# A change to a kernel

A Trainium2 kernel in raw Bass for eight cores. Each change is traced through the code before it is run; then its result is given, and at the end why.

## The inputs

From the reference program:

~~~python
kernel_name = 'mk_decoder_preln_d1_seqx_r8_2d7449'
~~~

The reference program's inputs, by name, type and shape, before any split over the cores:

~~~text
x: float32 [2, 256, 512]
ctx_4096: float32 [2, 512, 512]
L0_attn_norm_w: float32 [512]
L0_attn_in_proj_w: float32 [18560, 512]
L0_attn_conv_w: float32 [10240, 4]
L0_attn_conv_b: float32 [10240]
L0_attn_dt_bias: float32 [128]
L0_attn_A_log: float32 [128]
L0_attn_Dp: float32 [128]
L0_attn_gnorm_w: float32 [8192]
L0_attn_out_proj_w: float32 [512, 8192]
L0_xattn_x1_scale: float32 [1]
L0_xattn_x1_zp: float32 [1]
L0_xattn_x2_scale: float32 [1]
L0_xattn_x2_zp: float32 [1]
L0_ffn_W_up: float32 [512, 512]
L0_ffn_gate_w: float32 [4, 512]
L0_ffn_expert_bias: float32 [4]
L0_ffn_lora_A: float32 [4, 8, 512]
L0_ffn_lora_B: float32 [4, 512, 8]
~~~

## The kernel

This version passes the check below. Parts that the changes do not touch are left out, as marked.

~~~python
from contextlib import ExitStack
import numpy as np
import concourse.bass as bass
from concourse import mybir
P = 128
D_MODEL = 512
HALF = D_MODEL // 2
KT = D_MODEL // P
SEQS, SEQ = 2, 256
CORES = 8
OWN = SEQS * SEQ // CORES
WIN = SEQ
HIST = WIN - OWN
# ... lines 14 to 20 stand in the diff
HB = 8
HD = 64
DUO = 4 * HD
# ... lines 24 to 28 left out
QRAW = 5
TAPS = 4
CONVS = 2 + PAIRS
# ... lines 32 to 46 left out
class Steps:
    def __init__(self, sem, names):
        self.sem, self.names, self.made = sem, list(names), 0
    def did(self, ins, name):
        assert self.names[self.made] == name, (self.names[self.made], name)
        self.made += 1
# ... lines 53 to 60 stand in the diff
        top = [(nc.sbuf_base + 63) // 64 * 64]
        def put(name, shape, dt=F32, at=top):
            size = int(np.prod(shape[1:])) * (2 if dt == BF16 else 4)
            t = nc.alloc_sbuf_tensor_at(name, shape, dt, offset=at[0])
            at[0] += (size + 31) // 32 * 32
            return t
        ident = put("ident", [P, P])
        ident_bf = put("ident_bf", [P, P], BF16)
        pair = put("pair", [P, P])
        upper = put("upper", [P, P])
# ... lines 71 to 82 stand in the diff
        stats = put("stats", [P, 2, 6])
        mv = put("mv", [P, 2, 2])
        var_e = put("var_e", [P, 1])
        rstd_t = put("rstd_t", [P, 1])
        warm = put("warm", [P, 2])
# ... lines 88 to 92 left out
        dt_h = put("dt_h", [P, WIN])
        acs_h = put("acs_h", [P, WIN])
        f_tab = put("f_tab", [P, GROUPS, DUOS, 2, 4])
        acs_col = put("acs_col", [P, GROUPS, HB])
        dt_col = put("dt_col", [P, GROUPS, HB])
        eacs_col = put("eacs_col", [P, GROUPS, HB])
        early = [top[0]]
        xt = put("xt", [P, 2, D_MODEL])
# ... lines 101 to 110 stand in the diff
        fsrc = put("fsrc", [P, P + HIST])
        colsrc = put("colsrc", [P, 3, 2, OWN])
        ctx_raw = put("ctx_raw", [P, KT, D_MODEL], at=early)
        wup = put("wup", [P, KT, D_MODEL], at=early)
        acc = put("acc", [OWN, D_MODEL], at=early)
# ... lines 116 to 122 stand in the diff
        wo_raw = put("wo_raw", [P, QRAW, 2, D_MODEL])
        w_hi = put("w_hi", [P, WRING, D_MODEL], F32R)
# ... lines 125 to 171 left out
        assert top[0] <= nc.sbuf_usable_end, (top[0], nc.sbuf_usable_end)
        def bank(name):
            return stack.enter_context(nc.psum_tensor(name, [P, 512], F32))
# ... lines 175 to 185 stand in the diff
        gate_in = [sem(f"gate_in{i}") for i in range(QRAW)]
        wo_in = [sem(f"wo_in{i}") for i in range(QRAW)]
# ... lines 188 to 192 left out
        pool_pre = Steps(sem("pool_pre"), (
            "half", "zero_ident", "zero_ident_bf", "zero_pair", "ones_upper", "one_row", "ones_f0", "ones_f1",
            "zero_osum", "ident", "ident_bf", "pair0", "pair1", "pair2", "upper", "causal0", "causal1",
            "scale0", "scale1", "rstd", "residual"))
# ... lines 197 to 207 stand in the diff
        proj_made = sem("proj_made")
        tapped = sem("tapped")
# ... lines 210 to 251 left out
        def has(g):
            return 0 <= g < GROUPS
# ... lines 254 to 275 left out
        def _(sp):
            def load_bc(g):
                past(sp, proj_made, slot(g - 2, -1) + 1)
                sp.dma_start(bc_raw[:, g % 2], w_bc[g]).then_inc(bc_in[g % 2], 16)
            def load_hid(g, half):
                m = 2 * g + half
                before, part = divmod(m - HRAW, 2)
# ... lines 283 to 290 stand in the diff
                first = 0 if g == 0 else 4 * g + QRAW - 4
                for n in range(first, min(4 * (g + 1) + QRAW - 4, 4 * GROUPS)):
                    past(sp, out_made, n - QRAW + 1)
                    sp.dma_start(wo_raw[:, n % QRAW], w_out[n]).then_inc(wo_in[n % QRAW], 16)
            def load_rows(g):
                past(sp, diff_made, g - 1)
# ... lines 297 to 311 stand in the diff
            sp.dma_start(acs_rows.rearrange("b h t -> (b h) t"), acs_h[:, HIST:WIN]).then_inc(rows_out, 16)
            sp.wait_ge(rows_out, 16)
            load_rows(0)
            load_rows(1)
            for g in range(1, GROUPS + 1):
                if has(g):
                    load_gate(g)
# ... lines 319 to 326 left out
                if g == 1:
                    sp.wait_ge(*pool_pre.until("residual"))
                    sp.dma_start(ctx_raw[:], ctx_in).then_inc(ctx_loaded, 16)
                if g == 4:
                    for dst, src in ((wup, w_up), (wz, w_z), (lb, lora_b)):
                        sp.dma_start(dst[:], src).then_inc(ffn_in, 16)
            sp.wait_ge(*vec_tail.until("res"))
            for b in range(2):
                sp.dma_start(out[:, b * HALF:(b + 1) * HALF], res[b * OWN:(b + 1) * OWN]).then_inc(stored, 16)
            sp.wait_ge(stored, 32)
        @block.gpsimd
        def _(pool):
# ... lines 339 to 346 left out
            pool.wait_ge(*pool_pre.until("zero_osum"))
# ... lines 348 to 350 left out
            for n, base in enumerate((0, OWN, -OWN)):
                pool_pre.did(nc.gpsimd.affine_select(out=pair[:], in_=pair[:], compare_op=ALU.not_equal, fill=1.0,
                                                     base=base, pattern=[[-1, P]], channel_multiplier=1), f"pair{n}")
                pool.wait_ge(*pool_pre.until(f"pair{n}"))
            pool_pre.did(nc.gpsimd.affine_select(out=upper[:], in_=upper[:], compare_op=ALU.is_ge, fill=0.0, base=0,
                                                 pattern=[[1, P]], channel_multiplier=-1), "upper")
            pool.wait_ge(*pool_pre.until("upper"))
            for b in range(2):
                own = slice(b * OWN, (b + 1) * OWN)
                pool_pre.did(nc.gpsimd.tensor_copy(causal[own, :], upper[own, own]), f"causal{b}")
                pool.wait_ge(*pool_pre.until(f"causal{b}"))
            for b in range(2):
                pool.wait_ge(*vec_pre.until(f"ms{b}"))
                pool_pre.did(nc.gpsimd.tensor_tensor(rms[:, b:b + 1], ms_e[:, b:b + 1], half_f[:, 0:1], ALU.pow),
                             f"scale{b}")
            pool.wait_ge(*vec_pre.until("var"))
            pool_pre.did(nc.gpsimd.tensor_tensor(rstd_t[:], var_e[:], half_f[:, 0:1], ALU.pow), "rstd")
            def low_parts(k):
                for n in tiles_of(k):
                    pool.wait_ge(w_hi_made, n + 1)
                    nc.gpsimd.tensor_tensor(w_lo[:, n % WRING, :], raw_of(n)[0], w_hi[:, n % WRING, :].bitcast(F32),
# ... lines 372 to 378 stand in the diff
                                        acs_col[:, g, :].unsqueeze(2).to_broadcast([P, HB, OWN]), ALU.subtract
                                        ).then_inc(diff_made, 1)
# ... lines 381 to 383 left out
                nc.gpsimd.tensor_tensor(skip[:], pair[:, 0:OWN].unsqueeze(1).to_broadcast([P, HB, OWN]),
                                        d_all[:, g, :].unsqueeze(2).to_broadcast([P, HB, OWN]), ALU.mult
# ... lines 386 to 390 left out
            def skip_mixed(g):
                pool.wait_ge(dt_mixed, g + 1)
                pool.wait_ge(skip_made, g + 1)
                nc.gpsimd.tensor_tensor(mix[:], mix[:], skip[:], ALU.add).then_inc(mix_made, 1)
# ... lines 395 to 398 left out
            def residual():
# ... lines 400 to 403 left out
                pool.wait_ge(*pool_pre.until("residual"))
            low_parts(0)
            low_parts(1)
            def step(g, i, k):
# ... lines 408 to 419 left out
                if i == (2 if g else 3) and has(g):
                    own_differences(g)
            slots(step)
            pool.wait_ge(rstd_made, GROUPS)
            for n in range(2):
                pool.wait_ge(*vec_tail.until(f"var{n}"))
                pool_tail.did(nc.gpsimd.tensor_tensor(rstd2[:, n:n + 1], var2[:, n:n + 1], half_f[0:OWN, 0:1], ALU.pow),
# ... lines 427 to 439 stand in the diff
                    act.wait_ge(loaded, count)
                    if n >= WRING:
# ... lines 442 to 449 stand in the diff
                                                 scale=nw[:, k:k + 1]), f"hf{k}")
            act.wait_ge(*act_pre.until("hf1"))
            for j in range(2):
                if j:
# ... lines 454 to 464 stand in the diff
                past(act, silu_made, k - 1)
                if k == 0:
                    act.wait_ge(*act_pre.until("conv_half"))
                parts = ((0, 0, 0, WIN), (1, WIN + OWN, WIN, OWN)) if i == 0 else tuple(
                    (2 * i + t, t * WIN, t * WIN, WIN) for t in range(2))
                for c, at, to, n in parts:
                    ins = nc.scalar.activation(cacc[:, k % 2, to:to + n], src[:, at:at + n], ACT.Identity,
                                               bias=conv_all[:, g, c, TAPS:TAPS + 1],
                                               scale=conv_all[:, g, c, TAPS - 1:TAPS])
# ... lines 474 to 483 left out
            def decay(g):
                act.wait_ge(diff_made, g + 1)
                nc.scalar.activation(dec[:], dec[:], ACT.Relu, scale=-1.0).then_inc(fall_made, 1)
                act.wait_ge(fall_made, g + 1)
                nc.scalar.activation(dec[:], dec[:], ACT.Exp, scale=-1.0).then_inc(decay_made, 1)
            def tanh_gate(g):
                act.wait_ge(gate_projected, KT * (g + 1))
                past(act, gate_made, g)
                nc.scalar.activation(thg[:], ps_g[:], ACT.Tanh, scale=0.5).then_inc(gate_tanh, 1)
            def squares(g):
                act.wait_ge(yg_made, g + 1)
                past(act, ss_summed, g)
                nc.scalar.activation(ysq[:], yg[:], ACT.Square, accum_out=ssq[:]).then_inc(ssq_made, 1)
            def context_scaled(k):
# ... lines 498 to 500 left out
                nc.scalar.activation(ctx_raw[:, k], ctx_raw[:, k], ACT.Relu, scale=inv[:, 1:2], bias=cst[:, 3:4]
                                     ).then_inc(ctx_scaled, 1)
            def context_levels(k):
                act.wait_ge(ctx_rounded, k + 1)
                nc.scalar.activation(lvl2[:, k], ctx_raw[:, k], ACT.Identity, bias=unround[:, 0:1]
# ... lines 506 to 514 stand in the diff
                                                 bias=acs_h[:, HIST - 1:HIST]), "fex")
                own = acs_h[:, HIST:WIN].unsqueeze(1).to_broadcast([P, 2, OWN])
                act_pre.did(nc.scalar.activation(colsrc[:, 0], own, ACT.Copy), "acs_twice")
                act_pre.did(nc.scalar.activation(colsrc[:, 2], own, ACT.Exp), "eacs_twice")
# ... lines 519 to 528 stand in the diff
                        act.dma_start(d_all[b * OWN:(b + 1) * OWN], d_tab[b:b + 1].to_broadcast([OWN, GROUPS, HB])
                                      ).then_inc(late_tabs_in, 16)
                if k:
                    high_parts(k + 2)
                if i == 2 and has(g):
# ... lines 534 to 540 left out
                if has(g):
                    tanh_conv(i, k)
                if i == (4 if g == LAST else 3) and has(g):
                    tanh_gate(g)
                if i == 3 and has(g) and g:
                    decay(g)
                if k == SLOTS:
# ... lines 548 to 553 stand in the diff
            act.wait_ge(*vec_tail.until("aff2"))
            act_tail.did(nc.scalar.activation(n_t[:], ps_p[0][0:OWN, :], ACT.Identity, scale=aff[:, 0:1],
                                              bias=aff[:, 1:2]), "affine")
            act.wait_ge(*pe_tail.until("lvl1_turned"))
            act_tail.did(nc.scalar.copy(lvl1_t[:].rearrange("d k t -> d (k t)"),
# ... lines 559 to 562 left out
        def _(pe):
# ... lines 564 to 567 left out
            def keep_warm(bank, n):
                for _ in range(n):
                    nc.tensor.matmul(bank[:, 0:P], ident_bf[:], ident_bf[:], start=True, stop=True)
            pe.wait_ge(*pool_pre.until("ident_bf"))
            keep_warm(ps_g, FIRST_WARM_UP)
            pe.wait_ge(*pool_pre.until("ident"))
# ... lines 574 to 580 left out
            def project_split(dst, n):
                pe.wait_ge(w_lo_made, n + 1)
                for k in range(KT):
                    if n == 0:
                        pe.wait_ge(*act_pre.until(f"hhi{k // 2}"))
# ... lines 586 to 589 left out
            def project(g, i, k):
                dst = ps_p[k % 2]
                past(pe, silu_made, k - 1)
                if i == 0:
                    project_split(dst[:, 0:WIN], TILES * g)
                    pe.wait_ge(bc_in[g % 2], 16 * (g // 2 + 1))
                    for kk in range(KT):
                        ins = nc.tensor.matmul(dst[:, WIN:WIN + P], bc_raw[:, g % 2, 1, kk * P:(kk + 1) * P],
                                               h_f[:, kk, P:WIN], start=(kk == 0), stop=(kk == KT - 1))
                else:
                    for t, n in enumerate(tiles_of(k)):
# ... lines 601 to 606 stand in the diff
                for k in range(KT):
                    ins = nc.tensor.matmul(ps_o[:, 0:WIN], wdt[:, k * P:(k + 1) * P], h_f[:, k, :],
                                           start=(k == 0), stop=(k == KT - 1))
                pe_pre.did(ins, "dt")
            def turn_tables():
                pe.wait_ge(*vec_pre.until("f1"))
                pe.wait_ge(*act_pre.until("eacs_twice"))
                nc.tensor.transpose(ps_s[:, 0:P], fsrc[:, 0:P], ident[:])
                nc.tensor.transpose(ps_s[:, P:2 * P], fsrc[:, P:2 * P], ident[:])
                nc.tensor.transpose(ps_s[:, 2 * P:3 * P], fsrc[:, P + OWN:2 * P + OWN], ident[:])
                nc.tensor.transpose(ps_s[:, 3 * P:4 * P], colsrc[:, 0].rearrange("h b t -> h (b t)"), ident[:])
                for j in (1, 2):
                    ins = nc.tensor.transpose(ps_d[:, (j - 1) * P:j * P], colsrc[:, j].rearrange("h b t -> h (b t)"),
                                              ident[:])
                pe_pre.did(ins, "tables")
            def products_bc(g):
                past(pe, hcf_made, DUOS * (g - 1) + 3)
                pe.wait_ge(silu_made, slot(g, -1) + 1)
                dst = ps_t[BC % 2]
                for t in range(2):
                    nc.tensor.matmul(dst[:, t * OWN:(t + 1) * OWN], b_t[:, t * P:(t + 1) * P], c_t[:, g % 2, :],
# ... lines 628 to 632 left out
            def turn_duo(g, d, at):
# ... lines 634 to 645 left out
                for c in range(2):
                    for t in range(2):
                        ins = nc.tensor.transpose(ps_t[at % 2][:, (2 * c + t) * P:(2 * c + t + 1) * P],
                                                  hid[:, k % 2, t, c * P:(c + 1) * P], ident[:])
                ins.then_inc(turned, 1)
            def from_old(g, duos=(0, 1)):
# ... lines 652 to 657 stand in the diff
                    for b, part in enumerate(rows):
                        dst = ps_s[b * OWN:(b + 1) * OWN, at].rearrange("i (d c) -> i d c", c=DUO)
                        ins = nc.tensor.matmul(dst, cb_old[part, t, :],
# ... lines 661 to 664 left out
            def among_own(g, heads=range(HB)):
# ... lines 666 to 668 left out
                for h in heads:
                    for b in range(2):
                        own = slice(b * OWN, (b + 1) * OWN)
# ... lines 672 to 676 left out
            def project_gate(g):
                past(pe, gate_made, g)
                for k in range(KT):
                    n = KT * g + k
                    pe.wait_ge(gate_in[n % QRAW], 16 * (n // QRAW + 1))
                    for b in range(2):
                        ins = nc.tensor.matmul(ps_g[b * OWN:(b + 1) * OWN, :], h_f[:, k, HIST:WIN],
                                               gate_raw[:, n % QRAW, b * BLOCK:(b + 1) * BLOCK],
                                               start=(k == 0), stop=(k == KT - 1))
                    ins.then_inc(gate_projected, 1)
            def turn_y(g):
                pe.wait_ge(yg_made, g + 1)
                pe.wait_ge(hcf_made, DUOS * (g + 1) + (1 if has(g + 1) else 0))
# ... lines 690 to 692 left out
            def sum_squares(g):
                pe.wait_ge(ssq_made, g + 1)
                pe.wait_ge(ysum_made, g + 1)
                nc.tensor.matmul(ps_d[:, 0:1], pair[:], ssq[:], start=True, stop=True).then_inc(ss_summed, 1)
            def project_out(g, parts=range(4)):
                pe.wait_ge(yt_kept, g + 1)
                past(pe, out_added, g)
                for s in parts:
                    n = 4 * g + s
                    pe.wait_ge(wo_in[n % QRAW], 16 * (n // QRAW + 1))
# ... lines 703 to 713 left out
            def step(g, i, k):
# ... lines 715 to 719 left out
                if i == 0:
# ... lines 721 to 727 left out
                    if has(c):
                        turn_duo(c, 3, DUO3)
                if i == 1:
                    if has(c):
                        from_old(c, (1,) if c == LAST else (0, 1))
# ... lines 733 to 738 stand in the diff
                        keep_warm(ps_p[0], WARM_UP // 4)
                    if g == 0:
                        products_bc(g)
# ... lines 742 to 748 stand in the diff
                        turn_tables()
                    if has(g):
                        turn_duo(g, 1, DUO1)
                    if has(c):
                        turn_y(c)
                    if c == LAST:
                        keep_warm(ps_p[0], WARM_UP // 4)
# ... lines 756 to 766 left out
            pe.wait_ge(out_added, GROUPS)
# ... lines 768 to 811 left out
        def _(dve):
            def after(steps, name):
                dve.wait_ge(*steps.until(name))
            for b in range(2):
                dve.wait_ge(x_in[b], 16)
# ... lines 817 to 820 left out
                vec_pre.did(nc.vector.tensor_scalar(ms_e[:, b:b + 1], mv[:, b, 1:2], 1.0 + EPS, EPS * EPS, ALU.mult,
                                                    ALU.add), f"ms{b}")
            vec_pre.did(nc.vector.tensor_scalar_add(var_e[:], mv[:, 1, 1:2], EPS), "var")
            for b in range(2):
                after(pool_pre, f"scale{b}")
                vec_pre.did(nc.vector.tensor_scalar(hs[:, b, :], xt[:, b, :], mv[:, b, 0:1], rms[:, b:b + 1],
                                                    ALU.subtract, ALU.mult), f"hs{b}")
# ... lines 828 to 834 stand in the diff
                                                    nw[:, k:k + 1], None, ALU.mult), f"hf{k}")
            for j in range(2):
                after(act_pre, f"hhi{j}")
                kk = slice(2 * j, 2 * j + 2)
                vec_pre.did(nc.vector.tensor_tensor(h_lo[:, kk, :], h_f[:, kk, :], h_hi[:, kk, :].bitcast(F32),
                                                    ALU.subtract), f"hlo{j}")
            def conv(g, i, k):
                dve.wait_ge(tapped, k + 1)
                src = ps_p[k % 2]
                for j in range(1, TAPS):
                    for t in range(2):
# ... lines 846 to 848 left out
                        if i == 0 and t == 1:
                            dst = cacc[:, k % 2, WIN:WIN + OWN]
                            seen = src[:, WIN + OWN - j:WIN + P - j]
                        else:
                            dst = cacc[:, k % 2, t * WIN + j:(t + 1) * WIN]
                            seen = src[:, t * WIN:(t + 1) * WIN - j]
                        nc.vector.scalar_tensor_tensor(
                            out=dst, in0=seen, scalar=conv_all[:, g, c, TAPS - 1 - j:TAPS - j], in1=dst,
                            op0=ALU.mult, op1=ALU.add).then_inc(conved, 1)
# ... lines 858 to 893 left out
            def mix_cb(g):
                dve.wait_ge(decay_made, g + 1)
                dve.wait_ge(cb_made, g + 1)
                past(dve, ydiag_made, g)
                nc.vector.tensor_tensor(mix[:], dec[:], cb[:].unsqueeze(1).to_broadcast([P, HB, OWN]), ALU.mult
# ... lines 899 to 904 stand in the diff
                                        ).then_inc(yold_scaled, 1)
                dve.wait_ge(ydiag_made, g + 1)
                dve.wait_ge(yold_scaled, g + 1)
                nc.vector.tensor_tensor(y_sum[:], ps_d[:], y_old[:], ALU.add).then_inc(ysum_made, 1)
# ... lines 909 to 913 left out
            def keep_y(g):
# ... lines 915 to 918 left out
                nc.vector.tensor_tensor(
                    y_t[:].rearrange("c s b i -> c (s b) i"), ps_t[YT % 2][:].rearrange("c (s i) -> c s i", s=8),
                    gn_all[:, g, :].unsqueeze(2).to_broadcast([P, 8, OWN]), ALU.mult).then_inc(yt_kept, 1)
# ... lines 922 to 931 left out
            def add_out(g):
# ... lines 933 to 936 left out
                else:
                    after(pool_pre, "residual")
# ... lines 939 to 976 stand in the diff
                    vec_pre.did(nc.vector.tensor_tensor_scan(acs_h[:, t], one_row[:, 0:t.stop - t.start], ac_h[:, t],
                                                             0.0, ALU.mult, ALU.add), name)
            def factors():
                vec_pre.did(nc.vector.tensor_copy(colsrc[:, 1], dt_h[:, HIST:WIN].unsqueeze(1).to_broadcast(
                    [P, 2, OWN])), "dt_twice")
                after(act_pre, "fex")
                vec_pre.did(nc.vector.tensor_tensor(fsrc[:, 0:P], fex[:, 0:P], dt_h[:, 0:P], ALU.mult), "f0")
                after(pool_pre, "ones_f1")
                vec_pre.did(nc.vector.tensor_tensor(fsrc[:, P + OWN:P + 2 * OWN], fex[:, P:HIST], dt_h[:, P:HIST],
                                                    ALU.mult), "f1")
            def tables():
                after(pe_pre, "tables")
                turned_f = [ps_s[:, j * P:(j + 1) * P].rearrange("t (g d h) -> t g d h", d=DUOS, h=4) for j in range(3)]
                vec_pre.did(nc.vector.tensor_copy(f_tab[:, :, :, 0, :], turned_f[0]), "tab_f0")
                for b in range(2):
# ... lines 992 to 1005 stand in the diff
                scales.did(nc.vector.reciprocal(inv[:, 1:2], cst[:, 2:3]), "inv1")
                scales.did(nc.vector.tensor_scalar(shift[:, 0:1], cst[:, 1:2], -1.0, MID, ALU.mult, ALU.add), "shift0")
                scales.did(nc.vector.tensor_scalar(shift[:, 1:2], cst[:, 3:4], -1.0, MID, ALU.mult, ALU.add), "shift1")
# ... lines 1009 to 1029 left out
            def step(g, i, k):
# ... lines 1031 to 1037 left out
                if i == 4:
# ... lines 1039 to 1042 left out
                    elif has(g):
                        silu_gate(g)
                    if has(c) and c < LAST:
                        keep_y(c)
                    if g == LAST:
# ... lines 1048 to 1058 stand in the diff
                    if has(c):
                        keep_hid(c, 3, DUO3)
# ... lines 1061 to 1131 left out
            tail(nc.vector.tensor_reduce(lmax[:], hit[:], AX_X, ALU.max), "first")
# ... lines 1133 to 1142 left out
def kernel(**inputs):
# ... lines 1144 to 1151 left out
    w_hid = stationary(w[d_inner:2 * d_inner]).reshape(2 * GROUPS, 4, P, D_MODEL).transpose(0, 2, 1, 3)
    w_b = stationary(w[2 * d_inner:2 * d_inner + GROUPS * P])
    w_c = stationary(w[2 * d_inner + GROUPS * P:2 * d_inner + 2 * GROUPS * P])
    w_gate = w[:d_inner].reshape(GROUPS, GCH, KT, P).transpose(0, 2, 3, 1).reshape(GROUPS * KT, P, GCH)
    w_out = a["L0_attn_out_proj_w"].T.reshape(GROUPS, 2, 4, P, D_MODEL).transpose(0, 2, 3, 1, 4)
    conv = np.concatenate([a["L0_attn_conv_w"], a["L0_attn_conv_b"][:, None]], axis=1)
    hid_c = conv[:d_inner].reshape(GROUPS, PAIRS, P, TAPS + 1)
    bc_c = conv[d_inner:].reshape(2, GROUPS, 1, P, TAPS + 1)
    shared = {
        "w_hid": w_hid,
# ... lines 1162 to 1173 stand in the diff
            KT, P, NZ).transpose(1, 0, 2),
        "lora_b": a["L0_ffn_lora_B"].transpose(0, 2, 1).reshape(LORA, D_MODEL),
        "consts": np.concatenate([a["L0_xattn_x1_scale"], a["L0_xattn_x1_zp"], a["L0_xattn_x2_scale"],
                                  a["L0_xattn_x2_zp"], a["L0_ffn_expert_bias"]]).reshape(1, 8),
    }
    shared = {name: np.ascontiguousarray(value) for name, value in shared.items()}
    own_inputs = []
    for core in range(CORES):
        seq, part = divmod(core, SEQ // OWN)
        before = HIST - part * OWN
        window = np.zeros((WIN, D_MODEL), a["x"].dtype)
        window[before:] = a["x"][seq, :WIN - before]
        live = np.ones((1, WIN), np.float32)
# ... lines 1187 to 1194 stand in the diff
        value = own_inputs[0].get(name, shared.get(name))
        args.append(nc.dram_tensor("in_" + name, value.shape, F32, kind="ExternalInput").ap())
    acs_rows = nc.dram_tensor("acs_rows", (2 * GROUPS, HB, OWN), F32, kind="Internal").ap()
    out = nc.dram_tensor("out", (OWN, D_MODEL), F32, kind="ExternalOutput").ap()
    decoder_program(nc, *args, acs_rows, out)
# ... lines 1200 to 1202 left out
~~~

## The check

Each version is built for the chip and then run in the instruction-level simulator with its race detector on. The run must end, and the outputs must be finite and agree with the reference within bounds. A version can fail by a data race, a semaphore race, a deadlock, NaN or inf, wrong values, a read of memory that it has not written, or a refusal by the build. The simulator fills memory that was never written with NaN and refuses most reads of bytes that still belong to an earlier tile.

## Change 1, to the kernel above

~~~diff
--- before.py
+++ after.py
@@ -14,7 +14,8 @@
 GROUPS = 8
 LAST = GROUPS - 1
 WARM_UP = 44
-FIRST_WARM_UP = 56
+FIRST_WARM_UP = 40
+SECOND_WARM_UP = 12
 GCH = 1024
 PAIRS = GCH // P
 BLOCK = GCH // 2
@@ -53,8 +54,7 @@
         ins.then_inc(self.sem, 1)
     def until(self, name):
         return self.sem, self.names.index(name) + 1
-def decoder_program(nc, x_win, live_in, w_hid, w_bc, w_gate, w_dt, conv_tab, d_tab, gn_tab, nw_tab, dtb_tab,
-                    alog_tab, w_out, ctx_in, w_up, w_z, lora_b, consts, acs_rows, out):
+def decoder_program(nc, x_win, live_in, w_hid, w_bc, w_gate, w_dt, small_tab, d_tab, gn_tab, w_out, ctx_in, w_up, w_z, lora_b, consts, acs_rows, out):
     with ExitStack() as stack:
         def sem(name):
             return stack.enter_context(nc.semaphore(name))
@@ -71,12 +71,13 @@
         causal = put("causal", [P, OWN])
         half_f = put("half_f", [P, 2])
         one_row = put("one_row", [P, HIST])
-        nw = put("nw", [P, KT])
-        dtb = put("dtb", [P, 1])
-        alog = put("alog", [P, 1])
+        small = put("small", [P, KT + 2 + GROUPS * CONVS * (TAPS + 1)])
+        nw, dtb, alog = small[:, 0:KT], small[:, KT:KT + 1], small[:, KT + 1:KT + 2]
+        conv_flat = small[:, KT + 2:]
+        conv_all = conv_flat.rearrange("p (g c t) -> p g c t", g=GROUPS, c=CONVS)
+        exp_a = put("exp_a", [P, 1])
         neg_a = put("neg_a", [P, 1])
-        live = put("live", [P, WIN])
-        conv_all = put("conv_all", [P, GROUPS, CONVS, TAPS + 1])
+        live_row = put("live_row", [1, WIN])
         gn_all = put("gn_all", [P, GROUPS, PAIRS])
         d_all = put("d_all", [P, GROUPS, HB])
         cst = put("cst", [P, 8])
@@ -101,10 +102,8 @@
         ln = put("ln", [P, 2, D_MODEL])
         hs = put("hs", [P, 2, D_MODEL])
         wdt = put("wdt", [P, D_MODEL])
-        dtx = put("dtx", [P, WIN])
         dt_abs = put("dt_abs", [P, WIN])
-        ex = put("ex", [P, WIN])
-        zz = put("zz", [P, 2, WIN])
+        recip = put("recip", [P, WIN])
         poly = put("poly", [P, WIN])
         ac_h = put("ac_h", [P, WIN])
         fex = put("fex", [P, HIST])
@@ -116,7 +115,7 @@
         n_t = put("n_t", [OWN, D_MODEL], at=early)
         col = put("col", [OWN, D_MODEL], at=early)
         nrm = put("nrm", [OWN, D_MODEL], at=early)
-        assert early[0] <= top[0]
+        top[0] = max(top[0], early[0])
         bc_raw = put("bc_raw", [P, 2, 2, D_MODEL])
         hid_raw = put("hid_raw", [P, HRAW, 4, D_MODEL])
         gate_raw = put("gate_raw", [P, QRAW, GCH])
@@ -175,11 +174,12 @@
         ps_p = [bank("ps_p0"), bank("ps_p1")]
         ps_t = [bank("ps_t0"), bank("ps_t1")]
         ps_g, ps_s, ps_d, ps_o = bank("ps_g"), bank("ps_s"), bank("ps_d"), bank("ps_o")
+        dtx, live = ps_o[:, 0:WIN], ps_o[:, WIN:2 * WIN]
+        ex, zsq, z = ps_s[:, 0:WIN], ps_s[:, WIN:2 * WIN], ps_d[:, 0:WIN]
         x_in = [sem(f"x_in{b}") for b in range(2)]
-        nw_in = sem("nw_in")
-        conv_in = sem("conv_in")
+        small_in = sem("small_in")
+        live_row_in = sem("live_row_in")
         wdt_in = sem("wdt_in")
-        dt_tabs_in = sem("dt_tabs_in")
         late_tabs_in = sem("late_tabs_in")
         bc_in = [sem(f"bc_in{i}") for i in range(2)]
         hid_in = [sem(f"hid_in{i}") for i in range(HRAW)]
@@ -197,11 +197,11 @@
         vec_pre = Steps(sem("vec_pre"), (
             "stats0", "aggr0", "ms0", "stats1", "aggr1", "ms1", "var", "hs0", "hs1", "ln1",
             "hf2", "hf3", "hlo0", "hlo1",
-            "neg_a", "dtx", "ex2", "recip", "z", "zsq", "p13", "p11", "p9", "p7", "p5", "p3", "log1p", "softplus",
-            "dt", "ac", "acs_old", "acs_own", "dt_twice", "f0", "f1", "tab_f0", "tab_f1", "tab_f2",
-            "tab_c0", "tab_c1", "tab_c2", "tab_c3", "tab_c4", "tab_c5"))
+            "ex2", "recip", "z", "p11", "p9", "p7", "p5", "p3", "log1p", "softplus",
+            "dt", "ac", "acs_old", "acs_own", "dt_twice", "f0", "f1", "tab_f0", "tab_f1", "tab_f2"))
         act_pre = Steps(sem("act_pre"), (
-            "warm", "hf0", "hf1", "hhi0", "hhi1", "conv_half", "exp_a", "abs", "ex", "fex", "acs_twice", "eacs_twice"))
+            "warm", "conv_half", "exp_a", "neg_a", "hf0", "hf1", "hhi0", "hhi1", "abs", "ex", "dtx", "zsq", "p13",
+            "fex", "acs_twice", "eacs_twice", "tab_c0", "tab_c1", "tab_c2", "tab_c3", "tab_c4", "tab_c5"))
         pe_pre = Steps(sem("pe_pre"), ("turn_h0", "turn_h1", "dt", "tables"))
         w_hi_made = sem("w_hi_made")
         w_lo_made = sem("w_lo_made")
@@ -283,8 +283,10 @@
                 past(sp, w_lo_made, TILES * before + 1 + 4 * (part + 1))
                 sp.dma_start(hid_raw[:, m % HRAW], w_hid[m]).then_inc(hid_in[m % HRAW], 16)
             def load_gate(g):
-                first = 0 if g == 0 else KT * g + QRAW - KT
-                for n in range(first, min(KT * (g + 1) + QRAW - KT, KT * GROUPS)):
+                first = KT * g + QRAW - KT
+                gate_blocks(first, min(first + KT, KT * GROUPS))
+            def gate_blocks(first, end):
+                for n in range(first, end):
                     past(sp, gate_projected, n - QRAW + 1)
                     sp.dma_start(gate_raw[:, n % QRAW], w_gate[n]).then_inc(gate_in[n % QRAW], 16)
             def load_wo(g):
@@ -297,15 +299,15 @@
                 for b in range(2):
                     src = acs_rows[2 * g + b:2 * g + b + 1].to_broadcast([OWN, HB, OWN])
                     sp.dma_start(rows[b * OWN:(b + 1) * OWN, g % 2], src).then_inc(rows_in[g % 2], 16)
-            for b in range(2):
-                sp.dma_start(xt[:, b], x_win[b * P:(b + 1) * P]).then_inc(x_in[b], 16)
+            sp.dma_start(xt[:, 0], x_win[0:P]).then_inc(x_in[0], 16)
+            sp.dma_start(wdt[:], w_dt).then_inc(wdt_in, 16)
             load_bc(0)
-            sp.dma_start(wdt[:], w_dt).then_inc(wdt_in, 16)
             load_hid(0, 0)
+            gate_blocks(0, KT)
             load_hid(0, 1)
-            load_gate(0)
             load_bc(1)
             load_hid(1, 0)
+            gate_blocks(KT, QRAW)
             load_wo(0)
             load_hid(1, 1)
             sp.wait_ge(*vec_pre.until("acs_own"))
@@ -372,7 +374,7 @@
                                             ALU.subtract).then_inc(w_lo_made, 1)
             def own_differences(g):
                 if g == 0:
-                    pool.wait_ge(*vec_pre.until("tab_c5"))
+                    pool.wait_ge(*act_pre.until("tab_c5"))
                 pool.wait_ge(rows_in[g % 2], 32 * (g // 2 + 1))
                 past(pool, cb_mixed, g)
                 nc.gpsimd.tensor_tensor(dec[:], rows[:, g % 2],
@@ -427,13 +429,11 @@
                               f"rstd{n}")
         @block.scalar
         def _(act):
-            act.dma_start(nw[:], nw_tab).then_inc(nw_in, 16)
-            act.dma_start(live[:], live_in.to_broadcast([P, WIN])).then_inc(dt_tabs_in, 16)
+            act.dma_start(xt[:, 1], x_win[P:2 * P]).then_inc(x_in[1], 16)
+            act.dma_start(small[:], small_tab).then_inc(small_in, 16)
+            act.dma_start(live_row[:], live_in).then_inc(live_row_in, 16)
             act.wait_ge(*pool_pre.until("half"))
             act_pre.did(nc.scalar.activation(warm[:], half_f[:], ACT.Exp), "warm")
-            act.dma_start(conv_all[:], conv_tab).then_inc(conv_in, 16)
-            for dst, src in ((dtb, dtb_tab), (alog, alog_tab)):
-                act.dma_start(dst[:], src).then_inc(dt_tabs_in, 16)
             def high_parts(k):
                 for n in tiles_of(k):
                     raw, loaded, count = raw_of(n)
@@ -442,8 +442,11 @@
                         g, t = divmod(n - WRING, TILES)
                         act.wait_ge(proj_made, slot(g, -1 if t == 0 else (t - 1) // 2) + 1)
                     nc.scalar.activation(w_hi[:, n % WRING, :], raw, ACT.Copy).then_inc(w_hi_made, 1)
-            high_parts(0)
-            act.wait_ge(nw_in, 16)
+            act.wait_ge(small_in, 16)
+            act_pre.did(nc.scalar.activation(conv_flat, conv_flat, ACT.Copy, scale=0.5), "conv_half")
+            act_pre.did(nc.scalar.activation(exp_a[:], alog, ACT.Exp), "exp_a")
+            act.wait_ge(*act_pre.until("exp_a"))
+            act_pre.did(nc.scalar.activation(neg_a[:], exp_a[:], ACT.Copy, scale=-1.0), "neg_a")
             act.wait_ge(*pe_pre.until("turn_h0"))
             for k in range(2):
                 act_pre.did(nc.scalar.activation(h_f[:, k, :], ps_t[0][:, k * WIN:(k + 1) * WIN], ACT.Copy,
@@ -454,11 +457,7 @@
                     act.wait_ge(*vec_pre.until("hf3"))
                 act_pre.did(nc.scalar.activation(h_hi[:, 2 * j:2 * j + 2, :], h_f[:, 2 * j:2 * j + 2, :], ACT.Copy),
                             f"hhi{j}")
-            high_parts(1)
-            act.wait_ge(conv_in, 16)
-            act_pre.did(nc.scalar.activation(conv_all[:], conv_all[:], ACT.Copy, scale=0.5), "conv_half")
-            act.wait_ge(dt_tabs_in, 16 * 3)
-            act_pre.did(nc.scalar.activation(neg_a[:], alog[:], ACT.Exp), "exp_a")
+            high_parts(0)
             def tap(g, i, k):
                 src = ps_p[k % 2]
                 act.wait_ge(proj_made, k + 1)
@@ -506,9 +505,25 @@
                                      ).then_inc(lvl2_made, 1)
             def step_sizes():
                 act.wait_ge(*pe_pre.until("dt"))
-                act_pre.did(nc.scalar.activation(dt_abs[:], ps_o[:, 0:WIN], ACT.Abs, bias=dtb[:, 0:1]), "abs")
+                act_pre.did(nc.scalar.activation(dt_abs[:], ps_o[:, 0:WIN], ACT.Abs, bias=dtb), "abs")
                 act.wait_ge(*act_pre.until("abs"))
-                act_pre.did(nc.scalar.activation(ex[:], dt_abs[:], ACT.Exp, scale=-1.0), "ex")
+                act_pre.did(nc.scalar.activation(ex, dt_abs[:], ACT.Exp, scale=-1.0), "ex")
+                high_parts(1)
+                act_pre.did(nc.scalar.activation(dtx, ps_o[:, 0:WIN], ACT.Relu, bias=dtb), "dtx")
+            def step_squares():
+                act.wait_ge(*vec_pre.until("z"))
+                act_pre.did(nc.scalar.activation(zsq, z, ACT.Square), "zsq")
+                act.wait_ge(*act_pre.until("zsq"))
+                act_pre.did(nc.scalar.activation(poly[:], zsq, ACT.Copy, scale=1.0 / 13), "p13")
+            def own_columns():
+                act.wait_ge(*pe_pre.until("tables"))
+                for j, (tab, src) in enumerate(((acs_col, ps_s[:, 3 * P:4 * P]), (dt_col, ps_d[:, 0:P]),
+                                                (eacs_col, ps_d[:, P:2 * P]))):
+                    for b in range(2):
+                        own = slice(b * OWN, (b + 1) * OWN)
+                        act_pre.did(nc.scalar.copy(
+                            tab[own], src[own, :].rearrange("t (g b h) -> t g b h", b=2, h=HB)[:, :, b, :]),
+                            f"tab_c{2 * j + b}")
             def factors():
                 act.wait_ge(*vec_pre.until("acs_own"))
                 act_pre.did(nc.scalar.activation(fex[:], acs_h[:, 0:HIST], ACT.Exp, scale=-1.0,
@@ -519,10 +534,11 @@
             def step(g, i, k):
                 if k == 0:
                     step_sizes()
-                    high_parts(2)
                 if has(g):
                     tap(g, i, k)
                 if k == 0:
+                    step_squares()
+                    high_parts(2)
                     for dst, src in ((gn_all, gn_tab), (cst, consts.to_broadcast([P, 8]))):
                         act.dma_start(dst[:], src).then_inc(late_tabs_in, 16)
                     for b in range(2):
@@ -548,6 +564,8 @@
                     decay(0)
                 if k == 2:
                     factors()
+                if k == 3:
+                    own_columns()
             slots(step)
             act.wait_ge(*vec_tail.until("stats0"))
             act_tail.did(nc.scalar.copy(acc[:], ps_p[0][0:OWN, :]), "acc")
@@ -601,6 +619,10 @@
                         ins = project_split(dst[:, t * WIN:(t + 1) * WIN], n)
                 ins.then_inc(proj_made, 1)
             def project_steps():
+                keep_warm(ps_g, SECOND_WARM_UP)
+                pe.wait_ge(live_row_in, 16)
+                pe.wait_ge(*pool_pre.until("one_row"))
+                nc.tensor.matmul(live, one_row[0:1, 0:P], live_row[:], start=True, stop=True)
                 pe.wait_ge(wdt_in, 16)
                 pe.wait_ge(*act_pre.until("hf1"))
                 pe.wait_ge(*vec_pre.until("hf3"))
@@ -652,6 +674,8 @@
                 pe.wait_ge(cb_old_made, g + 1)
                 pe.wait_ge(hcf_made, DUOS * g + 2 + duos[-1] + 1)
                 past(pe, yold_scaled, g)
+                if g == 0:
+                    pe.wait_ge(*act_pre.until("tab_c5"))
                 n = len(duos) * DUO
                 at = slice(duos[0] * DUO, duos[0] * DUO + n)
                 for t, rows in ((0, (slice(0, P),) * 2), (1, (slice(OWN, P), slice(0, OWN)))):
@@ -733,6 +757,8 @@
                         among_own(c, range(HB // 2, HB) if c == LAST else range(HB))
                     if has(g) and g:
                         products_bc(g)
+                if k == 1:
+                    project_gate(g)
                 if i == 2:
                     if c == LAST:
                         column_sums()
@@ -742,7 +768,7 @@
                     elif has(g):
                         turn_duo(g, 0, DUO0)
                 if i == 3:
-                    if has(g):
+                    if has(g) and g:
                         project_gate(g)
                     if g == 0:
                         turn_duo(g, 0, DUO0)
@@ -828,7 +854,7 @@
             after(pool_pre, "rstd")
             vec_pre.did(nc.vector.tensor_scalar(ln[OWN:P, 1, :], xt[OWN:P, 1, :], mv[OWN:P, 1, 0:1], rstd_t[OWN:P, :],
                                                 ALU.subtract, ALU.mult), "ln1")
-            dve.wait_ge(nw_in, 16)
+            dve.wait_ge(small_in, 16)
             after(pe_pre, "turn_h1")
             for k in (2, 3):
                 vec_pre.did(nc.vector.tensor_scalar(h_f[:, k, :], ps_t[1][:, (k - 2) * WIN:(k - 1) * WIN],
@@ -899,6 +925,8 @@
                                         ).then_inc(cb_mixed, 1)
             def outputs(g):
                 dve.wait_ge(yold_made, g + 1)
+                if g == 0:
+                    after(act_pre, "tab_c5")
                 nc.vector.tensor_tensor(y_old[:].rearrange("i (h p) -> i h p", h=HB),
                                         ps_s[:].rearrange("i (h p) -> i h p", h=HB),
                                         eacs_col[:, g, :].unsqueeze(2).to_broadcast([P, HB, HD]), ALU.mult
@@ -939,38 +967,30 @@
                 nc.vector.scalar_tensor_tensor(out=osum[:], in0=ps_o[:], scalar=rstd_g[:, 0:1], in1=osum[:],
                                                op0=ALU.mult, op1=ALU.add).then_inc(out_added, 1)
             def softplus_start():
-                after(act_pre, "exp_a")
-                dve.wait_ge(dt_tabs_in, 16 * 3)
-                vec_pre.did(nc.vector.tensor_scalar_mul(neg_a[:], neg_a[:], -1.0), "neg_a")
-                after(act_pre, "abs")
-                vec_pre.did(nc.vector.tensor_scalar(dtx[:], ps_o[:, 0:WIN], dtb[:, 0:1], 0.0, ALU.add, ALU.max), "dtx")
                 after(act_pre, "ex")
-                vec_pre.did(nc.vector.tensor_scalar_add(poly[:], ex[:], 2.0), "ex2")
+                vec_pre.did(nc.vector.tensor_scalar_add(poly[:], ex, 2.0), "ex2")
                 after(vec_pre, "ex2")
-                vec_pre.did(nc.vector.reciprocal(zz[:, 1, :], poly[:]), "recip")
+                vec_pre.did(nc.vector.reciprocal(recip[:], poly[:]), "recip")
                 after(vec_pre, "recip")
-                vec_pre.did(nc.vector.tensor_tensor(zz[:, 0, :], ex[:], zz[:, 1, :], ALU.mult), "z")
-                after(vec_pre, "z")
-                vec_pre.did(nc.vector.tensor_tensor(zz[:, 1, :], zz[:, 0, :], zz[:, 0, :], ALU.mult), "zsq")
+                vec_pre.did(nc.vector.tensor_tensor(z, ex, recip[:], ALU.mult), "z")
             def softplus_log():
-                after(vec_pre, "zsq")
-                vec_pre.did(nc.vector.tensor_scalar_mul(poly[:], zz[:, 1, :], 1.0 / 13), "p13")
-                last = "p13"
+                after(act_pre, "p13")
                 for c in (11, 9, 7, 5, 3):
-                    after(vec_pre, last)
-                    last = f"p{c}"
-                    vec_pre.did(nc.vector.scalar_tensor_tensor(out=poly[:], in0=poly[:], scalar=1.0 / c,
-                                                               in1=zz[:, 1, :], op0=ALU.add, op1=ALU.mult), last)
-                after(vec_pre, last)
-                vec_pre.did(nc.vector.scalar_tensor_tensor(out=poly[:], in0=poly[:], scalar=1.0, in1=zz[:, 0, :],
+                    vec_pre.did(nc.vector.scalar_tensor_tensor(out=poly[:], in0=poly[:], scalar=1.0 / c, in1=zsq,
+                                                               op0=ALU.add, op1=ALU.mult), f"p{c}")
+                    after(vec_pre, f"p{c}")
+                vec_pre.did(nc.vector.scalar_tensor_tensor(out=poly[:], in0=poly[:], scalar=1.0, in1=z,
                                                            op0=ALU.add, op1=ALU.mult), "log1p")
-            def softplus_end():
+            def softplus_dt():
                 after(vec_pre, "log1p")
-                vec_pre.did(nc.vector.scalar_tensor_tensor(out=dt_h[:], in0=poly[:], scalar=2.0, in1=dtx[:],
+                after(act_pre, "dtx")
+                vec_pre.did(nc.vector.scalar_tensor_tensor(out=dt_h[:], in0=poly[:], scalar=2.0, in1=dtx,
                                                            op0=ALU.mult, op1=ALU.add), "softplus")
                 after(vec_pre, "softplus")
-                vec_pre.did(nc.vector.tensor_tensor(dt_h[:], dt_h[:], live[:], ALU.mult), "dt")
+                vec_pre.did(nc.vector.tensor_tensor(dt_h[:], dt_h[:], live, ALU.mult), "dt")
+            def softplus_sums():
                 after(vec_pre, "dt")
+                after(act_pre, "neg_a")
                 vec_pre.did(nc.vector.tensor_scalar(ac_h[:], dt_h[:], neg_a[:, 0:1], None, ALU.mult), "ac")
                 after(vec_pre, "ac")
                 for t, name in ((slice(0, HIST), "acs_old"), (slice(HIST, WIN), "acs_own")):
@@ -992,14 +1012,7 @@
                     duos = slice(2 * b, 2 * b + 2)
                     vec_pre.did(nc.vector.tensor_copy(f_tab[:, :, duos, 1, :], turned_f[1 + b][:, :, duos, :]),
                                 f"tab_f{b + 1}")
-                for j, (tab, src) in enumerate(((acs_col, ps_s[:, 3 * P:4 * P]), (dt_col, ps_d[:, 0:P]),
-                                                (eacs_col, ps_d[:, P:2 * P]))):
-                    for b in range(2):
-                        own = slice(b * OWN, (b + 1) * OWN)
-                        vec_pre.did(nc.vector.tensor_copy(
-                            tab[own], src[own, :].rearrange("t (g b h) -> t g b h", b=2, h=HB)[:, :, b, :]),
-                            f"tab_c{2 * j + b}")
-                after(vec_pre, "tab_c5")
+                after(vec_pre, "tab_f2")
             def quant_scales():
                 dve.wait_ge(late_tabs_in, 16 * 4)
                 scales.did(nc.vector.reciprocal(inv[:, 0:1], cst[:, 0:1]), "inv0")
@@ -1048,11 +1061,13 @@
                         keep_squares(c)
                 if has(g):
                     conv(g, i, k)
+                if k == 0:
+                    softplus_log()
                 if k == 1:
-                    softplus_log()
+                    softplus_dt()
                 if k == 2:
+                    softplus_sums()
                     keep_cb(g)
-                    softplus_end()
                 if i == 0:
                     if has(g - 2) and g - 2 != LAST - 1:
                         keep_squares(g - 2)
@@ -1162,12 +1177,11 @@
         "w_bc": np.stack([w_b, w_c], axis=2),
         "w_gate": w_gate,
         "w_dt": stationary(w[2 * d_inner + 2 * GROUPS * P:])[0],
-        "conv_tab": np.concatenate([bc_c[0], bc_c[1], hid_c], axis=1).transpose(2, 0, 1, 3),
+        "small_tab": np.concatenate([
+            a["L0_attn_norm_w"].reshape(KT, P).T, a["L0_attn_dt_bias"].reshape(P, 1), a["L0_attn_A_log"].reshape(P, 1),
+            np.concatenate([bc_c[0], bc_c[1], hid_c], axis=1).transpose(2, 0, 1, 3).reshape(P, -1)], axis=1),
         "d_tab": a["L0_attn_Dp"].reshape(GROUPS, 2, HB).transpose(1, 0, 2),
         "gn_tab": a["L0_attn_gnorm_w"].reshape(GROUPS, 2, 4, P).transpose(3, 0, 2, 1).reshape(P, GROUPS, PAIRS),
-        "nw_tab": a["L0_attn_norm_w"].reshape(KT, P).T,
-        "dtb_tab": a["L0_attn_dt_bias"].reshape(P, 1),
-        "alog_tab": a["L0_attn_A_log"].reshape(P, 1),
         "w_out": w_out.reshape(4 * GROUPS, P, 2, D_MODEL),
         "w_up": a["L0_ffn_W_up"].T.reshape(KT, P, D_MODEL).transpose(1, 0, 2),
         "w_z": np.concatenate([a["L0_ffn_lora_A"].reshape(LORA, D_MODEL), a["L0_ffn_gate_w"]]).T.reshape(
@@ -1187,8 +1201,8 @@
         live[:, :before] = 0.0
         ctx = np.ascontiguousarray(a["ctx_4096"][seq].reshape(KT, P, D_MODEL).transpose(1, 0, 2))
         own_inputs.append({"x_win": window, "live": live, "ctx": ctx})
-    order = ("x_win", "live", "w_hid", "w_bc", "w_gate", "w_dt", "conv_tab", "d_tab", "gn_tab", "nw_tab", "dtb_tab",
-             "alog_tab", "w_out", "ctx", "w_up", "w_z", "lora_b", "consts")
+    order = ("x_win", "live", "w_hid", "w_bc", "w_gate", "w_dt", "small_tab", "d_tab", "gn_tab", "w_out",
+             "ctx", "w_up", "w_z", "lora_b", "consts")
     nc = bacc.Bacc("TRN2", target_bir_lowering=False, num_devices=1)
     args = []
     for name in order:
~~~

### Trace

1. Hunks in order.
 - Constants: FIRST_WARM_UP 56→40, new SECOND_WARM_UP 12.
 - Signature: six small tables become `small_tab`.
 - SBUF: `small` holds nw, dtb, alog and conv; `exp_a` and `live_row` [1, WIN] are new; dtx, ex and zz leave SBUF; `recip` is new; `top[0] = max(top[0], early[0])`.
 - PSUM: dtx and live in `ps_o`, ex and zsq in `ps_s`, z in `ps_d`.
 - Semaphores: `small_in` and `live_row_in` replace nw_in, conv_in and dt_tabs_in. Step names move from vec_pre to act_pre.
 - SP: load order changes, with `gate_blocks`.
 - Pool: own_differences waits on act_pre tab_c5.
 - ACT: early loads, conv_half/exp_a/neg_a earlier, high_parts moved, dtx/zsq/p13 and `own_columns` added.
 - PE: live matmul, tab_c5 wait in from_old, project_gate(0) at k == 1.
 - DVE: softplus split over k = 0, 1, 2; six table copies leave `tables`.
 - Host: `small_tab` packed.

2. Packed table. KT = 4, GROUPS = 8, CONVS = 2 + 8 = 10, TAPS + 1 = 5, so the width is 6 + 400 = 406. The host concatenates 4 + 1 + 1 + 400 columns in the same order, and conv flattens as (g, c, t), matching the rearrange. `conv_half` scales only columns 6 onward, so nw, dtb and alog keep their values. ACT and DVE both wait `small_in` 16 before their first read. The taps wait conv_half at k == 0, and DVE conv follows `tapped`. Contents and order agree.

3. Early region. It loses dtx 1 KiB, ex 1 KiB and zz 2 KiB, and gains recip 1 KiB. The tail buffers at `early` may now run past the old top. Could bc_raw then overlap nrm? The `max` line pushes top beyond them. ctx_raw is 8 KiB over xt and ln, as before, and is loaded after "residual". wup comes at g == 4, long after hs, wdt, dt_abs and recip are dead. No overlap arises.

4. Step name order. ACT emits warm, conv_half, exp_a, neg_a, hf0, hf1, hhi0, hhi1, abs, ex, dtx, zsq, p13, then fex, acs_twice, eacs_twice at k = 2 and tab_c0..5 at k = 3. The tuple has this order. DVE emits ex2, recip, z, p11..p3, log1p (k = 0), softplus, dt (k = 1), ac, acs_old, acs_own (k = 2). This also matches, so no assertion fires on the printed lines.

5. live in `ps_o`. The matmul has K = 1, `one_row[0:1, 0:P]` against `live_row[:]`, output [128, 256] at columns 256..511, after waits on `live_row_in` and "one_row". The dt matmul then issues start=True in the same bank. Does that destroy live? The Trainium skill's PSUM page says first_mm clears bits over the bank, not data. Live was a finished single matmul, so its data stays. The next printed writer of ps_o, project_out, waits yt_kept, which comes from DVE much later.

6. Operands. z: in0 ex in PSUM, in1 recip in SBUF. p11: poly SBUF, zsq PSUM. log1p: poly, z. softplus: poly, dtx. dt: dt_h, live. Each DVE instruction has one PSUM input. The PSUM outputs are fp32, legal for ACT and DVE.

7. Softplus handover. ACT writes ex to ps_s; DVE waits "ex", reads it, writes poly, recip, then z to ps_d. ACT waits "z" before Square reads ps_d and writes ps_s, then waits zsq before p13 overwrites poly. DVE's reads of poly finished before z. DVE waits p13 before p11 and each p(c) before the next. ACT touches neither ps_s nor ps_d again before k = 3. dtx in ps_o follows the wait on "abs", and DVE waits "dtx". turn_tables overwrites ps_s and ps_d only after "f1", which follows this whole DVE chain. Each pair is ordered.

8. Deadlock. ACT k = 0: step_sizes needs pe "dt"; high_parts(1) needs raw loads that precede any long SP wait; tap(0) needs projection 0, which needs tile 0 from high_parts(0), now after hhi1. step_squares needs z, which needs only ex. DVE's conv(0) needs tapped 1, before step_squares. project_gate(0) at k = 1 needs gate blocks 0..3, issued before hid(0, 1) with nonpositive past values. Block 4 follows, and g = 1 starts at 4 + 1 = 5, so none is skipped or repeated. turn_tables at i == 3 needs eacs_twice from ACT k = 2, so own_columns at k = 3 does not wait on itself. The printed waits show no cycle.

9. own_columns against `tables`. Before, DVE made all nine copies. Now DVE does `after(pe_pre, "tables")` and reads `ps_s[:, j * P:(j + 1) * P]` for j = 0..2, while ACT does `act.wait_ge(*pe_pre.until("tables"))` and reads `ps_s[:, 3 * P:4 * P]`. Columns 0..383 and 384..511 are one 2 KiB bank, and both cover the same quadrants (tab_c0 on partitions 0..63, the DVE copies on all 128). One semaphore releases both engines.

10. Is there another order? ACT never waits on tab_f0, tab_f1 or tab_f2 in a printed line. DVE waits tab_c5 only in `outputs(0)`, much later. ACT's step 3 calls tanh_conv before own_columns; its body is left out, and it may wait for conv(0, 3). That would order the two only if DVE runs `tables` ahead of that conv. The call site of `tables` is left out. turn_tables comes in PE step 3 after factors that depend on DVE's softplus_sums of step 2, which makes a call after conv 3 plausible, but this is not shown.

11. Does a read against a read count? The Trainium skill's PSUM page says that any two different engines on one bank and quadrant collide, ScalarE read with VectorE read included, at disjoint columns too. The old code honoured this: DVE waited "abs" before its own dtx read of ps_o, a pair of reads only. The new pair has no such wait.

12. Remaining places. from_old(0) waits tab_c5 before PE overwrites ps_s. The Pool's wait on tab_c5 reaches the ps_d writers through dec and mix. ACT's ps_d reads of columns 0..255 meet no DVE read.

13. Weighing. Data flow, names, space and deadlock hold on the printed lines. The one fault is the unordered ScalarE and VectorE access to bank ps_s after "tables". It rests on an unseen call site and on the detector counting two reads as a bank conflict, so certainty is moderate. The forecast is a data race by PSUM bank conflict at tab_c0/tab_c1 against tab_f0..tab_f2.

Verdict before the run: it fails with a data race (chance of passing: 42 in 100).

### Result

The version failed with a data race.

~~~text
PsumBankConflict: PSUM bank conflict (core 0): Activation READ(ps_s) and the earlier DVE READ(ps_s) both use PSUM bank 5, partitions 0-31, and nothing orders them: the earlier instruction is DVE instruction #69 and engine Activation is only synchronized with DVE instructions through #66.
Prior Instruction I-3432 : DVE TensorCopy out=[dt.float32@f_tab_75_set+20:[[256, 128], [32, 8], [8, 2], [1, 4]]] in=[dt.float32@ps_s_set+264:[[512, 128], [16, 8], [1, 8]]]  update:S[vec_pre]++1
Current Instruction I-735 : ACT TensorCopy wait:S[pe_pre]>=4 out=[dt.float32@acs_col_76_set:[[64, 64], [1, 64]]] in=[dt.float32@ps_s_set+384:[[512, 64], [16, 8], [1, 8]]]  update:S[act_pre]++1
~~~

## Trying a fix

Steps 9 to 11 found this. Offset 264 is 2 * P + 8, so DVE #69 is tab_f2; offset 384 is tab_c0. ACT waits only for pe_pre 4. own_columns must wait for tab_f2, count 34 of vec_pre, which orders the three DVE reads before its copies.

~~~diff
--- before.py
+++ after.py
@@ -517,4 +517,5 @@
                 act_pre.did(nc.scalar.activation(poly[:], zsq, ACT.Copy, scale=1.0 / 13), "p13")
             def own_columns():
+                act.wait_ge(*vec_pre.until("tab_f2"))
                 act.wait_ge(*pe_pre.until("tables"))
                 for j, (tab, src) in enumerate(((acs_col, ps_s[:, 3 * P:4 * P]), (dt_col, ps_d[:, 0:P]),
~~~

All ACT reads of bank ps_s in own_columns now follow tab_f0 to tab_f2, and the next DVE read, in outputs(0), already waits for tab_c5. The new risk is a deadlock, since the call of tables is left out. The message names tab_f2 as earlier than tab_c0, the first copy of own_columns, so DVE likely needs nothing from ACT beyond that point. A fault later in the run, hidden so far, remains possible. Chance of passing: 85 in 100.

The patched version passed the check.

The run confirms that one wait in `own_columns` removes the conflict and that it closes no cycle, the risk the forecast inferred from the message because the call of `tables` is left out; the patched version was not run on a chip. It cures the fault and orders somewhat more than the rule asks: `tab_c2` to `tab_c5` read `ps_d`, need no such order, and now wait too.

## Why change 1 failed

The deciding rule stands in the message and in the Trainium skill's PSUM page: two engines on one bank and quadrant collide, two reads at disjoint columns included. In the kernel before, all nine table copies ran on DVE, one engine, so no such pair existed. That page measured error 1004 and wrong read data on trn2, so an overlap on a chip does harm.

The trace in hindsight. The cause was found. Steps 9 to 11 decided it.

Step 11 applies the rule rightly. The old wait on "abs" that it names orders two reads of `ps_o`, and in the printed lines it also puts DVE's read behind PE's "dt" matmul.

Step 1 is false in "six small tables": `small_tab` replaces four, `conv_tab`, `nw_tab`, `dtb_tab` and `alog_tab`. Step 5 is false in naming `project_out` the next printed writer of `ps_o`: ACT's "dtx" writes columns 0 to 255 of that bank first, and the matmuls of `project_out` are left out. Its conclusion stands, since "dtx" does not touch the columns of `live`.

Step 10 left open whether a left-out line orders the pair; the message settles that none does. Step 13's doubt whether two reads count is settled too: they do. Steps 3 and 5 leaned partly on lines left out. The patched version differs from the failing one in a single wait, so its pass points to no second fault.

To carry over. When copies out of PSUM are moved from one engine to another, list which banks each engine then reads after the shared wait; disjoint columns of one bank in the same quadrants still need an order, even for two reads.
